# A change to a kernel

A Trainium2 kernel in Tile for eight cores. Each change is traced through the code before it is run; then its result is given, and at the end why.

## The inputs

From the reference program:

~~~python
kernel_name = 'mk_hybrid_d1_jaxref_r8_16f0fa'
~~~

The reference program's inputs, by name, type and shape, before any split over the cores:

~~~text
L0_attn_a_x: bfloat16 [8, 512, 128]
L0_attn_a_in_proj_w: bfloat16 [512, 128]
L0_attn_a_sel_proj_w: bfloat16 [2072, 128]
L0_attn_a_out_proj_w: bfloat16 [128, 512]
L0_attn_a_A_log: bfloat16 [8]
L0_attn_a_dt_bias: bfloat16 [8]
L0_attn_a_rms_weight: bfloat16 [512]
L0_attn_b_in_proj_w: bfloat16 [384, 128]
L0_attn_b_in_proj_b: bfloat16 [384]
L0_attn_b_out_proj_w: bfloat16 [128, 128]
L0_attn_b_out_proj_b: bfloat16 [128]
L0_ffn_weight: bfloat16 [128, 128]
L0_ffn_alpha: bfloat16 [1]
L0_ffn_bias: bfloat16 [128]
~~~

## The kernel

This version passes the check below.

~~~python
import math
import concourse.tile as tile
from concourse import mybir
F32 = mybir.dt.float32
BF16 = mybir.dt.bfloat16
AF = mybir.ActivationFunctionType
OP = mybir.AluOpType
AX = mybir.AxisListType
MM = OP.mult
NPE = 2
LAG = 3
def input_shard_spec() -> dict[str, tuple]:
    return {"L0_attn_a_x": (("core_a", "core_b", "hbm"), None, None)}
def kernel(tc: tile.TileContext, ins: dict, outs: list) -> None:
    nc = tc.nc
    V, S, G, T, Y = nc.vector, nc.scalar, nc.gpsimd, nc.tensor, nc.sync
    out = outs[0]
    x = ins["L0_attn_a_x"]
    win = ins["L0_attn_a_in_proj_w"]
    wsel = ins["L0_attn_a_sel_proj_w"]
    wout = ins["L0_attn_a_out_proj_w"]
    with (
        tc.sbuf_pool(name="sb", bufs=1) as sb,
        tc.sbuf_pool(name="wk", bufs=3) as wk,
        tc.psum_pool(name="pA", bufs=2) as pA,
        tc.psum_pool(name="pB", bufs=2) as pB,
        tc.psum_pool(name="pC", bufs=2) as pC,
        tc.psum_pool(name="pD", bufs=2) as pD,
    ):
        def ps(pool, shape, dtype=F32, name="p"):
            return pool.tile(shape, dtype, name=name, tag="p")
        S.preload_act_table_set("natural_log_exp_and_others")
        xa = sb.tile([128, 4, 128], BF16, name="xa")
        Y.dma_start(out=xa[:], in_=x[0].rearrange("(c p) d -> p c d", p=128))
        ws_n = sb.tile([24, 128], BF16, name="ws_n")
        Y.dma_start(out=ws_n[:], in_=wsel[2048:2072, :])
        dtb = sb.tile([128, 8], BF16, name="dtb")
        G.dma_start(out=dtb[:], in_=ins["L0_attn_a_dt_bias"][:].partition_broadcast(128))
        alog = sb.tile([128, 8], BF16, name="alog")
        G.dma_start(out=alog[:], in_=ins["L0_attn_a_A_log"][:].partition_broadcast(128))
        wu_n = sb.tile([128, 4, 128], BF16, name="wu_n")
        Y.dma_start(out=wu_n[:], in_=win.rearrange("(p b) d -> p b d", b=4))
        wc = sb.tile([128, 4, 2, 128], BF16, name="wc")
        wb = sb.tile([128, 4, 3, 128], BF16, name="wb")
        for hh in range(2):
            pr = slice(hh * 64, hh * 64 + 64)
            Y.dma_start(out=wc[pr], in_=wsel[1024:2048, :].rearrange("(g k i j) d -> k i g j d", k=2, i=64, j=2)[hh])
            Y.dma_start(out=wb[pr, :, 0:2], in_=wsel[0:1024, :].rearrange("(g k i j) d -> k i g j d", k=2, i=64, j=2)[hh])
        wo_n = sb.tile([128, 4, 128], BF16, name="wo_n")
        Y.dma_start(out=wo_n[:], in_=wout.rearrange("o (b p) -> o b p", p=128))
        xr = sb.tile([128, 4, 128], BF16, name="xr")
        Y.dma_start(out=xr[:], in_=x[0].rearrange("(p c) d -> p c d", c=4))
        vecs = sb.tile([8, 128], BF16, name="vecs")
        Y.dma_start(out=vecs[0:4], in_=ins["L0_attn_a_rms_weight"].rearrange("(a b) -> a b", b=128))
        Y.dma_start(out=vecs[4:7], in_=ins["L0_attn_b_in_proj_b"].rearrange("(a b) -> a b", b=128))
        Y.dma_start(out=vecs[7:8], in_=ins["L0_attn_b_out_proj_b"].rearrange("(a b) -> a b", b=128))
        wf_n = sb.tile([128, 128], BF16, name="wf_n")
        Y.dma_start(out=wf_n[:], in_=ins["L0_ffn_weight"][:, :])
        alpha = sb.tile([128, 1], BF16, name="alpha")
        Y.dma_start(out=alpha[:], in_=ins["L0_ffn_alpha"][:].partition_broadcast(128))
        fbias = sb.tile([128, 128], BF16, name="fbias")
        Y.dma_start(out=fbias[:], in_=ins["L0_ffn_bias"][:].partition_broadcast(128))
        bo_b = sb.tile([128, 128], BF16, name="bo_b")
        Y.dma_start(out=bo_b[:], in_=ins["L0_attn_b_out_proj_b"][:].partition_broadcast(128))
        wqkv_n = sb.tile([128, 3, 128], BF16, name="wqkv_n")
        Y.dma_start(out=wqkv_n[:], in_=ins["L0_attn_b_in_proj_w"].rearrange("(p b) d -> p b d", b=3))
        wbo_n = sb.tile([128, 128], BF16, name="wbo_n")
        Y.dma_start(out=wbo_n[:], in_=ins["L0_attn_b_out_proj_w"][:, :])
        onesb = sb.tile([128, 128], BF16, name="onesb")
        V.memset(onesb[:], 1.0)
        eps5 = sb.tile([128, 1], F32, name="eps5")
        V.memset(eps5[:], 1e-5)
        eps6 = sb.tile([128, 1], F32, name="eps6")
        V.memset(eps6[:], 1e-6)
        toff = sb.tile([128, 2, 32], F32, name="toff")
        V.memset(toff[:, 0], 0.0)
        V.memset(toff[:, 1], 0.25)
        TTa = sb.tile([128, 4, 128], BF16, name="TTa")
        V.memset(TTa[:], 0.0)
        TTb = sb.tile([128, 4, 128], BF16, name="TTb")
        V.memset(TTb[:], 0.0)
        idb = sb.tile([128, 128], BF16, name="idb")
        G.affine_select(out=idb[:], in_=onesb[:], pattern=[[-1, 128]], compare_op=OP.is_equal,
                        fill=0.0, base=0, channel_multiplier=1)
        tri = sb.tile([128, 128], BF16, name="tri")
        G.affine_select(out=tri[:], in_=onesb[:], pattern=[[1, 128]], compare_op=OP.is_ge,
                        fill=0.0, base=0, channel_multiplier=-1)
        sh1 = sb.tile([128, 128], BF16, name="sh1")
        G.affine_select(out=sh1[:], in_=onesb[:], pattern=[[-1, 128]], compare_op=OP.is_equal,
                        fill=0.0, base=-1, channel_multiplier=1)
        sh2 = sb.tile([128, 128], BF16, name="sh2")
        G.affine_select(out=sh2[:], in_=onesb[:], pattern=[[-1, 128]], compare_op=OP.is_equal,
                        fill=0.0, base=127, channel_multiplier=128)
        zm = sb.tile([128, 128], BF16, name="zm")
        bigp = sb.tile([128, 128], BF16, name="bigp")
        V.memset(bigp[:], 30000.0)
        G.affine_select(out=zm[:], in_=bigp[:], pattern=[[1, 128]], compare_op=OP.is_gt,
                        fill=0.0, base=0, channel_multiplier=-1)
        G.affine_select(out=zm[:], in_=zm[:], pattern=[[1, 128]], compare_op=OP.is_ge,
                        fill=-30000.0, base=0, channel_multiplier=-1)
        blk0 = sb.tile([128, 16], BF16, name="blk0")
        G.affine_select(out=blk0[:], in_=onesb[:, 0:16], pattern=[[-8, 16]], compare_op=OP.is_ge,
                        fill=0.0, base=0, channel_multiplier=1)
        blk = sb.tile([128, 16], BF16, name="blk")
        G.affine_select(out=blk[:], in_=blk0[:], pattern=[[8, 16]], compare_op=OP.is_ge,
                        fill=0.0, base=7, channel_multiplier=-1)
        oht = sb.tile([128, 8], BF16, name="oht")
        V.tensor_tensor(out=oht[:], in0=idb[:, 0:8], in1=idb[:, 8:16], op=OP.add)
        def layernorm(src, dst):
            st = wk.tile([128, 4, 6], F32, name="bnst")
            mv = wk.tile([128, 4, 2], F32, name="bnmv")
            for c in range(4):
                V.bn_stats(out=st[:, c], in_=src[:, c])
                V.bn_aggr(out=mv[:, c], in_=st[:, c])
            lnv = wk.tile([128, 4], F32, name="lnv")
            S.activation(lnv[:], mv[:, :, 1], AF.Ln, bias=eps5[:])
            rs = wk.tile([128, 4], F32, name="rs")
            S.activation(rs[:], lnv[:], AF.Exp, scale=-0.5)
            for c in range(4):
                V.tensor_scalar(out=dst[:, c], in0=src[:, c], scalar1=mv[:, c, 0:1],
                                scalar2=rs[:, c:c + 1], op0=OP.subtract, op1=MM)
        def transpose4(src, pool):
            p = ps(pool, [128, 4, 128], BF16)
            for c in range(4):
                T.transpose(p[:, c], src[:, c], idb[:])
            return p
        def sm(name, shape=(128, 4, 8), dt=F32):
            return sb.tile(list(shape), dt, name=name)
        bc8 = lambda t: t[:].unsqueeze(1).to_broadcast([128, 4, 8])
        z1 = sb.tile([128, 4, 128], BF16, name="z1")
        layernorm(xa, z1)
        aneg = sm("aneg", (128, 8))
        S.activation(aneg[:], alog[:], AF.Exp)
        wsT = sb.tile([128, 24], BF16, name="wsT")
        p = ps(pD, [128, 24], BF16)
        T.transpose(p[:], ws_n[:], idb[0:24, 0:24])
        S.copy(wsT[:], p[:])
        zT = sb.tile([128, 4, 128], BF16, name="zT")
        p = transpose4(z1, pD)
        V.tensor_copy(zT[:], p[:])
        psc = ps(pA, [128, 4, 24])
        for c in range(4):
            T.matmul(psc[:, c], zT[:, c], wsT[:], start=True, stop=True)
        ex = sm("ex", (128, 2, 4, 8))
        a0 = sm("a0")
        V.tensor_tensor(out=a0[:], in0=psc[:, :, 0:8], in1=bc8(dtb), op=OP.add)
        V.scalar_tensor_tensor(out=ex[:, 0], in0=a0[:], scalar=-1.0, in1=a0[:], op0=MM, op1=OP.min)
        V.tensor_scalar(out=ex[:, 1], in0=psc[:, :, 8:16], scalar1=-1.0, scalar2=80.0, op0=MM, op1=OP.min)
        ee = sm("ee", (128, 2, 4, 8))
        S.activation(ee[:], ex[:], AF.Exp)
        l1 = sm("l1")
        S.activation(l1[:], ee[:, 0], AF.Ln, bias=1.0)
        S.preload_act_table_set("trig_and_small")
        vv = sm("vv", (128, 3, 4, 8))
        V.scalar_tensor_tensor(out=vv[:, 0], in0=a0[:], scalar=0.0, in1=l1[:], op0=OP.max, op1=OP.add)
        V.tensor_tensor(out=vv[:, 1], in0=vv[:, 0], in1=psc[:, :, 16:24], op=MM)
        vh = sm("vh", (128, 2, 3, 4, 8), BF16)
        V.tensor_copy(vh[:, 0, 0:2], vv[:, 0:2])
        V.tensor_tensor(out=vh[:, 1, 0:2], in0=vv[:, 0:2], in1=vh[:, 0, 0:2], op=OP.subtract)
        pcum = ps(pC, [128, 2, 4, 8])
        for k in range(2):
            T.matmul(pcum[:], tri[:], vh[:, k, 0:2], start=(k == 0), stop=False, skip_group_check=True)
        for j in range(1, 4):
            for k in range(2):
                T.matmul(pcum[:, 1, j:4], onesb[:], vh[:, k, 1, 0:4 - j], start=False,
                         stop=(j == 3 and k == 1), skip_group_check=True)
        MAGIC = 12582912.0
        ya = sm("ya", (128, 2, 32))
        V.scalar_tensor_tensor(out=ya[:], in0=pcum[:, 1].rearrange("p c h -> p (c h)").unsqueeze(1).to_broadcast([128, 2, 32]),
                               scalar=1.0 / (2.0 * math.pi), in1=toff[:], op0=MM, op1=OP.add)
        kk = sm("kk", (128, 2, 32))
        V.tensor_scalar(out=kk[:], in0=ya[:], scalar1=MAGIC, scalar2=MAGIC, op0=OP.add, op1=OP.subtract)
        V.tensor_tensor(out=ya[:], in0=ya[:], in1=kk[:], op=OP.subtract)
        S.activation(TTa[:, :, 0:16].rearrange("p c (k h) -> p k c h", k=2),
                     ya[:].rearrange("p k (c h) -> p k c h", c=4), AF.Sin, scale=6.283185)
        S.preload_act_table_set("natural_log_exp_and_others")
        p = transpose4(TTa, pD)
        TRa = sb.tile([128, 4, 128], BF16, name="TRa")
        V.tensor_copy(TRa[:], p[:])
        tdr = nc.dram_tensor("trig_rows", [16, 512], BF16)
        Y.dma_start(out=tdr[:, :], in_=TRa[0:16].rearrange("p c t -> p (c t)"))
        trig = sb.tile([128, 8, 2, 512], BF16, name="trig")
        for h in range(NPE, 8):
            Y.dma_start(out=trig[:, h], in_=tdr[:, :].rearrange("(k h) t -> h k t", k=2)[h].partition_broadcast(128))
        lam = sm("lam")
        V.tensor_scalar(out=lam[:], in0=ee[:, 1], scalar1=1.0, scalar2=None, op0=OP.add)
        V.reciprocal(out=lam[:], in_=lam[:])
        gam = sm("gam")
        V.tensor_tensor(out=gam[:], in0=lam[:], in1=vv[:, 0], op=MM)
        V.tensor_tensor(out=vv[:, 2], in0=vv[:, 0], in1=gam[:], op=OP.subtract)
        V.tensor_copy(vh[:, 0, 2], vv[:, 2])
        V.tensor_tensor(out=vh[:, 1, 2], in0=vv[:, 2], in1=vh[:, 0, 2], op=OP.subtract)
        ptot = ps(pC, [128, 2, 4, 8])
        for k in range(2):
            T.matmul(ptot[:, 0], onesb[:], vh[:, k, 0], start=(k == 0), stop=False, skip_group_check=True)
        for k in range(2):
            T.matmul(ptot[:, 1], sh1[:], vh[:, k, 2], start=False, stop=False, skip_group_check=True)
            T.matmul(ptot[:, 1, 0:3], sh2[:], vh[:, k, 2, 1:4], start=False, stop=(k == 1), skip_group_check=True)
        cumA = sm("cumA")
        V.scalar_tensor_tensor(out=cumA[:], in0=pcum[:, 0], scalar=-1.0, in1=bc8(aneg), op0=MM, op1=MM)
        V.tensor_copy(TTb[:, :, 0:8], cumA[:])
        V.tensor_tensor(out=TTb[:, :, 8:16], in0=cumA[:], in1=TTb[:, :, 0:8], op=OP.subtract)
        p = transpose4(TTb, pD)
        TRb = sb.tile([128, 4, 128], BF16, name="TRb")
        V.tensor_copy(TRb[:], p[:])
        ww = sm("ww", (128, 2, 4, 8))
        V.tensor_tensor(out=ww[:, 0], in0=gam[:], in1=ptot[:, 1], op=OP.add)
        V.tensor_copy(ww[:, 1], gam[:])
        V.tensor_scalar(out=ww[:], in0=ww[:], scalar1=1e-18, scalar2=None, op0=OP.max)
        lw = sm("lw", (128, 2, 4, 8))
        S.activation(lw[:], ww[:], AF.Ln)
        rr = sm("rr")
        V.tensor_tensor(out=rr[:], in0=lw[:, 1], in1=lw[:, 0], op=OP.subtract)
        bs = sm("bs")
        V.tensor_tensor(out=bs[:], in0=lw[:, 0], in1=cumA[:], op=OP.subtract)
        dec = sm("dec", (128, 3, 4, 8))
        V.scalar_tensor_tensor(out=dec[:, 2], in0=ptot[:, 0], scalar=-1.0, in1=bc8(aneg), op0=MM, op1=MM)
        V.tensor_tensor(out=dec[:, 0], in0=dec[:, 2], in1=bs[:], op=OP.add)
        V.tensor_copy(dec[:, 1], cumA[:])
        edec = sm("edec", (128, 3, 4, 8))
        S.activation(edec[:], dec[:], AF.Exp)
        wq = sm("wq", (128, 2, 4, 8))
        V.tensor_tensor(out=wq[:], in0=TTa[:, :, 0:16].rearrange("p c (k h) -> p k c h", k=2),
                        in1=edec[:, 0].unsqueeze(1).to_broadcast([128, 2, 4, 8]), op=MM)
        V.tensor_scalar(out=wb[:, :, 2], in0=wb[:, :, 0], scalar1=-1.0, scalar2=None, op0=MM)
        AT = sb.tile([128, 8, 3, 128], BF16, name="AT")
        for h in range(8):
            g, k = h // 2, (h % 2) * 64
            p = ps(pB, [128, 2, 128])
            T.matmul(p[:], wc[k:k + 64, g, 0], wb[k:k + 64, g, 0:2], start=True, stop=False)
            T.matmul(p[:], wc[k:k + 64, g, 1], wb[k:k + 64, g, 1:3], start=False, stop=True)
            S.copy(AT[:, h, 0:2], p[:])
            V.tensor_scalar(out=AT[:, h, 2], in0=p[:, 1], scalar1=-1.0, scalar2=None, op0=MM)
        wuT = sb.tile([128, 128, 4], BF16, name="wuT")
        p = transpose4(wu_n, pD)
        V.tensor_copy(wuT[:].rearrange("d p b -> d b p"), p[:])
        u = sb.tile([128, 4, 512], BF16, name="u")
        for c in range(4):
            p = ps(pA, [128, 512])
            T.matmul(p[:], zT[:, c], wuT[:].rearrange("d p b -> d (p b)"), start=True, stop=True)
            S.copy(u[:, c], p[:])
        uq = sb.tile([128, 2, 3, 512], BF16, name="uq")
        Q = sb.tile([128, 3, 2, 512], BF16, name="Q")
        for c in range(3):
            for k in range(2):
                G.tensor_tensor(out=uq[:, k, c].rearrange("p (h q) -> p h q", h=8),
                                in0=u[:, c].rearrange("p (h q) -> p h q", h=8),
                                in1=wq[:, k, c].unsqueeze(2).to_broadcast([128, 8, 64]), op=MM)
                p = ps(pA, [128, 512])
                T.matmul(p[:], z1[:, c], uq[:, k, c], start=True, stop=True)
                if c == 0:
                    S.copy(Q[:, c, k], p[:])
                else:
                    tmp = wk.tile([128, 512], F32, name="qtmp")
                    G.tensor_tensor(out=tmp[:].rearrange("p (h q) -> p h q", h=8),
                                    in0=Q[:, c - 1, k].rearrange("p (h q) -> p h q", h=8),
                                    in1=edec[:, 2, c].unsqueeze(2).to_broadcast([128, 8, 64]), op=MM)
                    V.tensor_tensor(out=Q[:, c, k], in0=p[:], in1=tmp[:], op=OP.add)
        yd = sb.tile([128, 4, 8, 64], BF16, name="yd")
        yo = sb.tile([128, 3, 8, 64], BF16, name="yo")
        yT = sb.tile([128, 4, 512], BF16, name="yT")
        yq = sb.tile([128, 4, 512], BF16, name="yq")
        PRs = {}
        def decay(h):
            DM = wk.tile([128, 4, 128], BF16, name="DM")
            for c in range(4):
                V.tensor_scalar(out=DM[:, c], in0=zm[:], scalar1=rr[:, c, h:h + 1], scalar2=0.0,
                                op0=OP.add, op1=OP.min)
            pe = ps(pC, [128, 4, 128])
            T.matmul(pe[:], oht[:, h:h + 1].to_broadcast([128, 128]), TRb[:], start=True, stop=False)
            T.matmul(pe[:], idb[:], DM[:], start=False, stop=True)
            E = wk.tile([128, 4, 128], BF16, name="E")
            for c in range(4):
                S.activation(E[:, c], pe[:, c], AF.Exp, bias=bs[:, c, h:h + 1])
            return E
        def rotate(h):
            zz = wk.tile([128, 2, 4, 128], BF16, name="zz")
            for k in range(2):
                if h < NPE:
                    p = ps(pA, [128, 4, 128])
                    T.matmul(p[:], idb[:, k * 8 + h:k * 8 + h + 1].to_broadcast([128, 128]), TRa[:],
                             start=True, stop=True)
                    V.tensor_tensor(out=zz[:, k], in0=zT[:], in1=p[:], op=MM)
                else:
                    V.tensor_tensor(out=zz[:, k], in0=zT[:], in1=trig[:, h, k].rearrange("p (c t) -> p c t", c=4), op=MM)
            PR = sb.tile([128, 2, 4, 128], BF16, name=f"PR{h}")
            p = ps(pB, [128, 4, 128])
            T.matmul(p[:], AT[:, h, 0], zz[:, 0], start=True, stop=False)
            T.matmul(p[:], AT[:, h, 2], zz[:, 1], start=False, stop=True)
            S.copy(PR[:, 0], p[:])
            p = ps(pB, [128, 4, 128])
            T.matmul(p[:], AT[:, h, 0], zz[:, 1], start=True, stop=False)
            T.matmul(p[:], AT[:, h, 1], zz[:, 0], start=False, stop=True)
            S.copy(PR[:, 1], p[:])
            PRs[h] = PR
            return zz, PR
        def inner(h, zz, PR, E):
            pg = ps(pC, [128, 4, 128])
            for c in range(4):
                T.matmul(pg[:, c], zz[:, 0, c], PR[:, 0, c], start=True, stop=False)
                T.matmul(pg[:, c], zz[:, 1, c], PR[:, 1, c], start=False, stop=True)
            M = wk.tile([128, 4, 128], BF16, name="M")
            V.tensor_tensor(out=M[:], in0=pg[:], in1=E[:], op=MM)
            py = ps(pD, [128, 4, 64])
            for c in range(4):
                T.matmul(py[:, c], M[:, c], u[:, c, h * 64:h * 64 + 64], start=True, stop=True)
            S.copy(yd[:, :, h], py[:])
        def off(h):
            PR = PRs[h]
            py = ps(pA, [128, 3, 64])
            hs = slice(h * 64, h * 64 + 64)
            for c in range(3):
                T.matmul(py[:, c], PR[:, 0, c + 1], Q[:, c, 0, hs], start=True, stop=False)
                T.matmul(py[:, c], PR[:, 1, c + 1], Q[:, c, 1, hs], start=False, stop=True)
            V.tensor_tensor(out=yo[:, :, h], in0=py[:],
                            in1=edec[:, 1, 1:4, h:h + 1].to_broadcast([128, 3, 64]), op=MM)
        def ytrans(b):
            p = ps(pD, [128, 4, 128])
            for c in range(4):
                T.matmul(p[:, c], yd[:, c, 2 * b:2 * b + 2].rearrange("p h q -> p (h q)"), idb[:],
                         start=True, stop=(c == 0), skip_group_check=True)
                if c:
                    T.matmul(p[:, c], yo[:, c - 1, 2 * b:2 * b + 2].rearrange("p h q -> p (h q)"), idb[:],
                             start=False, stop=True, skip_group_check=True)
            V.tensor_copy(yT[:, b].rearrange("p (c t) -> p c t", c=4), p[:])
            if b == 3:
                S.activation(yq[:, b].rearrange("p (c t) -> p c t", c=4), p[:], AF.Square)
            else:
                G.tensor_tensor(out=yq[:, b], in0=yT[:, b], in1=yT[:, b], op=MM)
        for h in range(8 + LAG):
            if h < 8:
                E = decay(h)
                zz, PR = rotate(h)
                inner(h, zz, PR, E)
            if h >= LAG:
                off(h - LAG)
                if (h - LAG) % 2 == 1:
                    ytrans((h - LAG) // 2)
        p = ps(pD, [128, 8], BF16)
        T.transpose(p[:], vecs[:], idb[0:8, 0:8])
        vecT = sb.tile([128, 8], F32, name="vecT")
        V.tensor_copy(vecT[:], p[:])
        p = transpose4(wo_n, pD)
        woT = sb.tile([128, 4, 128], BF16, name="woT")
        for b in range(4):
            V.tensor_scalar(out=woT[:, b], in0=p[:, b], scalar1=vecT[:, b:b + 1], scalar2=None, op0=MM)
        aw = sb.tile([128, 128], F32, name="aw")
        asum = sb.tile([128, 1], F32, name="asum")
        S.activation(aw[:], wf_n[:], AF.Abs, accum_out=asum[:])
        onesf = sb.tile([128, 128], F32, name="onesf")
        G.memset(onesf[:], 1.0)
        p = ps(pD, [128, 1])
        T.matmul(p[:], onesf[:], asum[:], start=True, stop=True)
        thr = sb.tile([128, 2], F32, name="thr")
        V.tensor_scalar(out=thr[:, 0:1], in0=p[:], scalar1=1.0 / 16384.0, scalar2=0.7, op0=MM, op1=MM)
        V.tensor_scalar(out=thr[:, 1:2], in0=thr[:, 0:1], scalar1=-1.0, scalar2=None, op0=MM)
        tn = sb.tile([128, 2, 128], BF16, name="tn")
        V.tensor_scalar(out=tn[:, 0], in0=wf_n[:], scalar1=thr[:, 0:1], scalar2=None, op0=OP.is_gt)
        V.tensor_scalar(out=tn[:, 1], in0=wf_n[:], scalar1=thr[:, 1:2], scalar2=None, op0=OP.is_lt)
        tern = sb.tile([128, 128], BF16, name="tern")
        V.tensor_tensor(out=tern[:], in0=tn[:, 0], in1=tn[:, 1], op=OP.subtract)
        V.tensor_scalar(out=tern[:], in0=tern[:], scalar1=alpha[:], scalar2=None, op0=MM)
        p = ps(pD, [128, 128], BF16)
        T.transpose(p[:], tern[:], idb[:])
        wtT = sb.tile([128, 128], BF16, name="wtT")
        V.tensor_copy(wtT[:], p[:])
        p = ps(pD, [128, 3, 128], BF16)
        for b in range(3):
            T.transpose(p[:, b], wqkv_n[:, b], idb[:])
        wqkvT = sb.tile([128, 128, 3], BF16, name="wqkvT")
        V.tensor_copy(wqkvT[:].rearrange("d p b -> d b p"), p[:])
        wqkvF = wqkvT[:].rearrange("d p b -> d (p b)")
        wvT = sb.tile([128, 8, 16], BF16, name="wvT")
        G.tensor_copy(wvT[:], wqkvF[:, 256:384].rearrange("p (h d) -> p d h", d=8))
        wbo_p = sb.tile([128, 8, 16], BF16, name="wbo_p")
        G.tensor_copy(wbo_p[:], wbo_n[:].rearrange("p (h d) -> p d h", d=8))
        p = ps(pD, [128, 2, 128], BF16)
        T.transpose(p[:, 0], wbo_n[:], idb[:])
        T.transpose(p[:, 1], wbo_p[:].rearrange("p d h -> p (d h)"), idb[:])
        wboT = sb.tile([128, 2, 128], BF16, name="wboT")
        V.tensor_copy(wboT[:], p[:])
        bvb = sb.tile([128, 128], BF16, name="bvb")
        V.tensor_copy(bvb[:], vecT[:, 6:7].to_broadcast([128, 128]))
        p = ps(pD, [128, 128])
        T.matmul(p[:], bvb[:], wboT[:, 0], start=True, stop=True)
        bof = sb.tile([128, 128], F32, name="bof")
        V.tensor_tensor(out=bof[:], in0=p[:], in1=bo_b[:], op=OP.add)
        fb4 = lambda: fbias[:].unsqueeze(1).to_broadcast([128, 4, 128])
        pss = ps(pC, [128, 4])
        pa = ps(pB, [128, 4, 128])
        for b in range(4):
            for c in range(4):
                lw_ = yT[:, b].rearrange("p (t c) -> p c t", c=4)[:, c]
                lq_ = yq[:, b].rearrange("p (t c) -> p c t", c=4)[:, c]
                T.matmul(pa[:, c], lw_, woT[:, b], start=(b == 0 and c == 0), stop=(b == 3 and c == 3), skip_group_check=True)
                T.matmul(pss[:, c:c + 1], lq_, onesb[:, 0:1], start=(b == 0 and c == 0), stop=(b == 3 and c == 3), skip_group_check=True)
        l2 = sb.tile([128, 4], F32, name="l2")
        S.activation(l2[:], pss[:], AF.Ln, bias=eps6[:], scale=1.0 / 512.0)
        r2 = sb.tile([128, 4], F32, name="r2")
        S.activation(r2[:], l2[:], AF.Exp, scale=-0.5)
        x1 = sb.tile([128, 4, 128], F32, name="x1")
        for c in range(4):
            V.scalar_tensor_tensor(out=x1[:, c], in0=pa[:, c], scalar=r2[:, c:c + 1], in1=xr[:, c],
                                   op0=MM, op1=OP.add)
        def ffn(src, dst):
            sbias = wk.tile([128, 4, 128], F32, name="sbias")
            G.tensor_tensor(out=sbias[:], in0=src[:], in1=fb4(), op=OP.add)
            z = wk.tile([128, 4, 128], BF16, name="zf")
            layernorm(src, z)
            p = transpose4(z, pD)
            zt = wk.tile([128, 4, 128], BF16, name="ztf")
            V.tensor_copy(zt[:], p[:])
            p = ps(pA, [128, 4, 128])
            for c in range(4):
                T.matmul(p[:, c], zt[:, c], wtT[:], start=True, stop=True)
            V.tensor_tensor(out=dst[:], in0=p[:], in1=sbias[:], op=OP.add)
        x2 = sb.tile([128, 4, 128], BF16, name="x2")
        ffn(x1, x2)
        x2r = sb.tile([128, 512], BF16, name="x2r")
        grp = [list(range(8))]
        with tc.collective(replica_groups=grp, shared_outs=[x2r[:]], sems=1) as cc:
            (recv,) = cc.sems
            inc = cc.remote_dma_broadcast_einops(
                x2r[:], x2[:].rearrange("p c d -> p (c d)"), remote_sem=recv,
                rearrange="R (S i) f -> S (R i) f")
            cc.wait_inc(recv, inc, acquire=[x2r[:]])
        x2v = x2r[:].rearrange("p (c d) -> p c d", c=4)
        z3 = sb.tile([128, 4, 128], BF16, name="z3")
        layernorm(x2v, z3)
        x2b = sb.tile([128, 4, 128], F32, name="x2b")
        G.tensor_tensor(out=x2b[:], in0=x2v, in1=bof[:].unsqueeze(1).to_broadcast([128, 4, 128]), op=OP.add)
        p = transpose4(z3, pD)
        z3D = sb.tile([128, 8, 2, 64], BF16, name="z3D")
        V.tensor_copy(z3D[:, :, 0].rearrange("p s (c i) -> p c s i", c=4), p[:].rearrange("p c (s i) -> p c s i", s=8))
        S.copy(z3D[:, :, 1].rearrange("p s (c i) -> p c s i", c=4), p[:].rearrange("p c (s i) -> p c s i", s=8))
        qT = sb.tile([128, 4, 128], BF16, name="qT")
        kT = sb.tile([128, 8, 64], BF16, name="kT")
        p = ps(pA, [128, 512])
        T.matmul(p[:], wqkvF[:, 0:128], z3D[:, :, 0], start=True, stop=True)
        S.activation(qT[:].rearrange("p a b -> p (a b)"), p[:], AF.Identity, bias=vecT[:, 4:5])
        p = ps(pA, [128, 512])
        T.matmul(p[:], wqkvF[:, 128:256], z3D[:, :, 0], start=True, stop=True)
        V.tensor_scalar(out=kT[:].rearrange("p a b -> p (a b)"), in0=p[:], scalar1=vecT[:, 5:6], scalar2=None, op0=OP.add)
        v = sb.tile([128, 8, 128], BF16, name="v")
        for half in range(2):
            p = ps(pB, [128, 4, 128])
            for q in range(4):
                s = half * 4 + q
                T.matmul(p[:, q], z3D[:, s].rearrange("p a b -> p (a b)"),
                         wvT[:], start=True, stop=True)
            S.copy(v[:, half * 4:half * 4 + 4], p[:])
        psS = ps(pC, [128, 4, 8, 16])
        for j in range(4):
            pr = wk.tile([128, 8, 2, 64], BF16, name="pr", bufs=4)
            V.tensor_tensor(out=pr[:], in0=qT[:, j].rearrange("p (a b) -> p a b", a=2).unsqueeze(1).to_broadcast([128, 8, 2, 64]),
                            in1=kT[:].unsqueeze(2).to_broadcast([128, 8, 2, 64]), op=MM)
            for s in range(8):
                T.matmul(psS[:, j, s], pr[:, s].rearrange("p a b -> p (a b)"), blk[:], start=True, stop=True)
        mx = sb.tile([128, 4, 16], F32, name="mx")
        V.tensor_reduce(out=mx[:], in_=psS[:].rearrange("p j s h -> p j h s"), axis=AX.X, op=OP.max)
        sd = sb.tile([128, 4, 8, 16], F32, name="sd")
        V.tensor_tensor(out=sd[:], in0=psS[:], in1=mx[:].unsqueeze(2).to_broadcast([128, 4, 8, 16]), op=OP.subtract)
        es = sb.tile([128, 4, 8, 16], BF16, name="es")
        S.activation(es[:], sd[:], AF.Exp, scale=1.0 / math.sqrt(8.0))
        psum = ps(pB, [128, 4, 16])
        for s in range(8):
            T.matmul(psum[:], idb[:], es[:, :, s], start=(s == 0), stop=(s == 7))
        rsum = sb.tile([128, 4, 16], F32, name="rsum")
        V.reciprocal(out=rsum[:], in_=psum[:])
        rsb = sb.tile([128, 4, 16], BF16, name="rsb")
        V.tensor_copy(rsb[:], rsum[:])
        pb = sb.tile([128, 4, 8, 16], BF16, name="pb")
        V.tensor_tensor(out=pb[:], in0=es[:], in1=rsb[:].unsqueeze(2).to_broadcast([128, 4, 8, 16]), op=MM)
        pT = ps(pD, [128, 4, 128])
        for j in range(4):
            pv = wk.tile([128, 8, 8, 16], BF16, name="pv", bufs=4)
            V.tensor_tensor(out=pv[:], in0=v[:].rearrange("p s (d h) -> p s d h", d=8),
                            in1=pb[:, j].unsqueeze(2).to_broadcast([128, 8, 8, 16]), op=MM)
            for s in range(8):
                T.matmul(pT[:, j], pv[:, s].rearrange("p d h -> p (d h)"), idb[:], start=(s == 0), stop=(s == 7))
        aT = sb.tile([128, 4, 8, 16], BF16, name="aT")
        S.copy(aT[:].rearrange("p c s i -> p s c i"), pT[:].rearrange("p j (s c i) -> p (j s) c i", s=2, c=4))
        p = ps(pA, [128, 4, 128])
        for c in range(4):
            T.matmul(p[:, c], aT[:, c].rearrange("p s i -> p (s i)"), wboT[:, 1], start=True, stop=True)
        x3 = sb.tile([128, 4, 128], F32, name="x3")
        V.tensor_tensor(out=x3[:], in0=p[:], in1=x2b[:], op=OP.add)
        x4 = sb.tile([128, 4, 128], BF16, name="x4")
        ffn(x3, x4)
        every = sb.tile([128, 8, 512], BF16, name="every")
        with tc.collective(replica_groups=grp, shared_outs=[every[:]], sems=1) as cc:
            (recv,) = cc.sems
            inc = cc.remote_dma_broadcast_einops(
                every[:], x4[:].rearrange("p c d -> p (c d)"), remote_sem=recv, repeat="R p f -> S p R f")
            cc.wait_inc(recv, inc, acquire=[every[:]])
        for s in range(8):
            eng = (Y, S)[s % 2]
            eng.dma_start(out=out[s].rearrange("(r i c) d -> i r (c d)", r=8, i=16),
                          in_=every[s * 16:(s + 1) * 16])
~~~

## The check

Each version is built for the chip and then run in the instruction-level simulator with its race detector on. The run must end, and the outputs must be finite and agree with the reference within bounds. A version can fail by a data race, a semaphore race, a deadlock, NaN or inf, wrong values, a read of memory that it has not written, or a refusal by the build. The simulator fills memory that was never written with NaN and refuses most reads of bytes that still belong to an earlier tile. Tile gives a tile its slot at its first write; tiles of one tag take their slots in the order in which the code first writes them, while other ready work may be reordered; a deadlock over slots is found when the kernel is built.

## Change 1, to the kernel above

~~~diff
--- before.py
+++ after.py
@@ -91,12 +91,10 @@
         sh2 = sb.tile([128, 128], BF16, name="sh2")
         G.affine_select(out=sh2[:], in_=onesb[:], pattern=[[-1, 128]], compare_op=OP.is_equal,
                         fill=0.0, base=127, channel_multiplier=128)
-        zm = sb.tile([128, 128], BF16, name="zm")
-        bigp = sb.tile([128, 128], BF16, name="bigp")
-        V.memset(bigp[:], 30000.0)
-        G.affine_select(out=zm[:], in_=bigp[:], pattern=[[1, 128]], compare_op=OP.is_gt,
-                        fill=0.0, base=0, channel_multiplier=-1)
-        G.affine_select(out=zm[:], in_=zm[:], pattern=[[1, 128]], compare_op=OP.is_ge,
+        um = sb.tile([128, 128], BF16, name="um")
+        zerob = sb.tile([128, 128], BF16, name="zerob")
+        V.memset(zerob[:], 0.0)
+        G.affine_select(out=um[:], in_=zerob[:], pattern=[[1, 128]], compare_op=OP.is_ge,
                         fill=-30000.0, base=0, channel_multiplier=-1)
         blk0 = sb.tile([128, 16], BF16, name="blk0")
         G.affine_select(out=blk0[:], in_=onesb[:, 0:16], pattern=[[-8, 16]], compare_op=OP.is_ge,
@@ -106,6 +104,13 @@
                         fill=0.0, base=7, channel_multiplier=-1)
         oht = sb.tile([128, 8], BF16, name="oht")
         V.tensor_tensor(out=oht[:], in0=idb[:, 0:8], in1=idb[:, 8:16], op=OP.add)
+        ohd = sb.tile([128, 8], BF16, name="ohd")
+        V.tensor_copy(ohd[:, 0:2], oht[:, 0:2])
+        V.tensor_tensor(out=ohd[:, 2:8], in0=oht[:, 2:8], in1=oht[:, 0:6], op=OP.subtract)
+        pEs = [ps(pA, [128, 4, 128], name=f"pE{k}") for k in range(2)]
+        for k in range(2):
+            T.matmul(pEs[k][:], idb[:], um[:].unsqueeze(1).to_broadcast([128, 4, 128]), start=True, stop=False,
+                     skip_group_check=True)
         def layernorm(src, dst):
             st = wk.tile([128, 4, 6], F32, name="bnst")
             mv = wk.tile([128, 4, 2], F32, name="bnmv")
@@ -136,9 +141,11 @@
         T.transpose(p[:], ws_n[:], idb[0:24, 0:24])
         S.copy(wsT[:], p[:])
         zT = sb.tile([128, 4, 128], BF16, name="zT")
-        p = transpose4(z1, pD)
+        p = ps(pD, [128, 4, 128], BF16)
+        for c in range(4):
+            ztr = T.transpose(p[:, c], z1[:, c], idb[:])
         V.tensor_copy(zT[:], p[:])
-        psc = ps(pA, [128, 4, 24])
+        psc = ps(pD, [128, 4, 24])
         for c in range(4):
             T.matmul(psc[:, c], zT[:, c], wsT[:], start=True, stop=True)
         ex = sm("ex", (128, 2, 4, 8))
@@ -150,7 +157,6 @@
         S.activation(ee[:], ex[:], AF.Exp)
         l1 = sm("l1")
         S.activation(l1[:], ee[:, 0], AF.Ln, bias=1.0)
-        S.preload_act_table_set("trig_and_small")
         vv = sm("vv", (128, 3, 4, 8))
         V.scalar_tensor_tensor(out=vv[:, 0], in0=a0[:], scalar=0.0, in1=l1[:], op0=OP.max, op1=OP.add)
         V.tensor_tensor(out=vv[:, 1], in0=vv[:, 0], in1=psc[:, :, 16:24], op=MM)
@@ -173,7 +179,10 @@
         V.tensor_tensor(out=ya[:], in0=ya[:], in1=kk[:], op=OP.subtract)
         S.activation(TTa[:, :, 0:16].rearrange("p c (k h) -> p k c h", k=2),
                      ya[:].rearrange("p k (c h) -> p k c h", c=4), AF.Sin, scale=6.283185)
-        S.preload_act_table_set("natural_log_exp_and_others")
+        reload = S.preload_act_table_set("natural_log_exp_and_others")
+        tc.keep_in_program_order(reload)
+        rest = tc.issue_after(reload.ins)
+        rest.__enter__()
         p = transpose4(TTa, pD)
         TRa = sb.tile([128, 4, 128], BF16, name="TRa")
         V.tensor_copy(TRa[:], p[:])
@@ -203,81 +212,81 @@
         p = transpose4(TTb, pD)
         TRb = sb.tile([128, 4, 128], BF16, name="TRb")
         V.tensor_copy(TRb[:], p[:])
-        ww = sm("ww", (128, 2, 4, 8))
-        V.tensor_tensor(out=ww[:, 0], in0=gam[:], in1=ptot[:, 1], op=OP.add)
-        V.tensor_copy(ww[:, 1], gam[:])
+        ww = sm("ww")
+        V.tensor_tensor(out=ww[:], in0=gam[:], in1=ptot[:, 1], op=OP.add)
+        nd = sm("nd")
         V.tensor_scalar(out=ww[:], in0=ww[:], scalar1=1e-18, scalar2=None, op0=OP.max)
-        lw = sm("lw", (128, 2, 4, 8))
+        lw = sm("lw")
         S.activation(lw[:], ww[:], AF.Ln)
-        rr = sm("rr")
-        V.tensor_tensor(out=rr[:], in0=lw[:, 1], in1=lw[:, 0], op=OP.subtract)
+        V.tensor_tensor(out=nd[:], in0=gam[:], in1=ww[:], op=OP.subtract)
         bs = sm("bs")
-        V.tensor_tensor(out=bs[:], in0=lw[:, 0], in1=cumA[:], op=OP.subtract)
+        V.tensor_tensor(out=bs[:], in0=lw[:], in1=cumA[:], op=OP.subtract)
         dec = sm("dec", (128, 3, 4, 8))
         V.scalar_tensor_tensor(out=dec[:, 2], in0=ptot[:, 0], scalar=-1.0, in1=bc8(aneg), op0=MM, op1=MM)
         V.tensor_tensor(out=dec[:, 0], in0=dec[:, 2], in1=bs[:], op=OP.add)
         V.tensor_copy(dec[:, 1], cumA[:])
         edec = sm("edec", (128, 3, 4, 8))
         S.activation(edec[:], dec[:], AF.Exp)
-        wq = sm("wq", (128, 2, 4, 8))
+        wq = sm("wq", (128, 2, 4, 8), BF16)
         V.tensor_tensor(out=wq[:], in0=TTa[:, :, 0:16].rearrange("p c (k h) -> p k c h", k=2),
                         in1=edec[:, 0].unsqueeze(1).to_broadcast([128, 2, 4, 8]), op=MM)
+        etot = sm("etot", dt=BF16)
+        V.tensor_copy(etot[:], edec[:, 2])
         V.tensor_scalar(out=wb[:, :, 2], in0=wb[:, :, 0], scalar1=-1.0, scalar2=None, op0=MM)
         AT = sb.tile([128, 8, 3, 128], BF16, name="AT")
-        for h in range(8):
-            g, k = h // 2, (h % 2) * 64
-            p = ps(pB, [128, 2, 128])
-            T.matmul(p[:], wc[k:k + 64, g, 0], wb[k:k + 64, g, 0:2], start=True, stop=False)
-            T.matmul(p[:], wc[k:k + 64, g, 1], wb[k:k + 64, g, 1:3], start=False, stop=True)
-            S.copy(AT[:, h, 0:2], p[:])
-            V.tensor_scalar(out=AT[:, h, 2], in0=p[:, 1], scalar1=-1.0, scalar2=None, op0=MM)
-        wuT = sb.tile([128, 128, 4], BF16, name="wuT")
+        with tc.issue_after(ztr.ins):
+            for h in range(8):
+                g, k = h // 2, (h % 2) * 64
+                p = ps(pB, [128, 2, 128])
+                T.matmul(p[:], wc[k:k + 64, g, 0], wb[k:k + 64, g, 0:2], start=True, stop=False)
+                T.matmul(p[:], wc[k:k + 64, g, 1], wb[k:k + 64, g, 1:3], start=False, stop=True)
+                S.copy(AT[:, h, 0:2], p[:])
+                V.tensor_scalar(out=AT[:, h, 2], in0=p[:, 1], scalar1=-1.0, scalar2=None, op0=MM)
+        wuT = sb.tile([128, 4, 128], BF16, name="wuT")
         p = transpose4(wu_n, pD)
-        V.tensor_copy(wuT[:].rearrange("d p b -> d b p"), p[:])
+        V.tensor_copy(wuT[:], p[:])
         u = sb.tile([128, 4, 512], BF16, name="u")
-        for c in range(4):
-            p = ps(pA, [128, 512])
-            T.matmul(p[:], zT[:, c], wuT[:].rearrange("d p b -> d (p b)"), start=True, stop=True)
+        def uproj(c):
+            p = ps(pC, [128, 512])
+            T.matmul(p[:], zT[:, c], wuT[:].rearrange("d b p -> d p b"), start=True, stop=True)
             S.copy(u[:, c], p[:])
         uq = sb.tile([128, 2, 3, 512], BF16, name="uq")
         Q = sb.tile([128, 3, 2, 512], BF16, name="Q")
-        for c in range(3):
+        h8 = lambda ap: ap.rearrange("p (h q) -> p h q", h=8)
+        def qstate(c):
             for k in range(2):
-                G.tensor_tensor(out=uq[:, k, c].rearrange("p (h q) -> p h q", h=8),
-                                in0=u[:, c].rearrange("p (h q) -> p h q", h=8),
+                V.tensor_tensor(out=h8(uq[:, k, c]), in0=h8(u[:, c]),
                                 in1=wq[:, k, c].unsqueeze(2).to_broadcast([128, 8, 64]), op=MM)
-                p = ps(pA, [128, 512])
-                T.matmul(p[:], z1[:, c], uq[:, k, c], start=True, stop=True)
-                if c == 0:
-                    S.copy(Q[:, c, k], p[:])
-                else:
-                    tmp = wk.tile([128, 512], F32, name="qtmp")
-                    G.tensor_tensor(out=tmp[:].rearrange("p (h q) -> p h q", h=8),
-                                    in0=Q[:, c - 1, k].rearrange("p (h q) -> p h q", h=8),
-                                    in1=edec[:, 2, c].unsqueeze(2).to_broadcast([128, 8, 64]), op=MM)
-                    V.tensor_tensor(out=Q[:, c, k], in0=p[:], in1=tmp[:], op=OP.add)
+                p = ps(pC, [128, 512])
+                T.matmul(p[:], z1[:, c], uq[:, k, c], start=True, stop=(c == 0))
+                if c:
+                    tmp = wk.tile([128, 512], BF16, name="qtmp")
+                    V.tensor_tensor(out=h8(tmp[:]), in0=h8(Q[:, c - 1, k]),
+                                    in1=etot[:, c].unsqueeze(2).to_broadcast([128, 8, 64]), op=MM)
+                    T.matmul(p[:], idb[:], tmp[:], start=False, stop=True)
+                S.copy(Q[:, c, k], p[:])
         yd = sb.tile([128, 4, 8, 64], BF16, name="yd")
         yo = sb.tile([128, 3, 8, 64], BF16, name="yo")
         yT = sb.tile([128, 4, 512], BF16, name="yT")
         yq = sb.tile([128, 4, 512], BF16, name="yq")
         PRs = {}
         def decay(h):
-            DM = wk.tile([128, 4, 128], BF16, name="DM")
-            for c in range(4):
-                V.tensor_scalar(out=DM[:, c], in0=zm[:], scalar1=rr[:, c, h:h + 1], scalar2=0.0,
-                                op0=OP.add, op1=OP.min)
-            pe = ps(pC, [128, 4, 128])
-            T.matmul(pe[:], oht[:, h:h + 1].to_broadcast([128, 128]), TRb[:], start=True, stop=False)
-            T.matmul(pe[:], idb[:], DM[:], start=False, stop=True)
+            pe = pEs[h % 2]
+            T.matmul(pe[:], ohd[:, h:h + 1].to_broadcast([128, 128]), TRb[:], start=False, stop=True,
+                     skip_group_check=True)
             E = wk.tile([128, 4, 128], BF16, name="E")
             for c in range(4):
                 S.activation(E[:, c], pe[:, c], AF.Exp, bias=bs[:, c, h:h + 1])
+            DG = wk.tile([128, 4, 128], BF16, name="DG")
+            G.tensor_tensor(out=DG[:], in0=idb[:].unsqueeze(1).to_broadcast([128, 4, 128]),
+                            in1=nd[:, :, h:h + 1].to_broadcast([128, 4, 128]), op=MM)
+            G.tensor_tensor(out=E[:], in0=E[:], in1=DG[:], op=OP.add)
             return E
         def rotate(h):
             zz = wk.tile([128, 2, 4, 128], BF16, name="zz")
             for k in range(2):
                 if h < NPE:
-                    p = ps(pA, [128, 4, 128])
+                    p = ps(pC, [128, 4, 128])
                     T.matmul(p[:], idb[:, k * 8 + h:k * 8 + h + 1].to_broadcast([128, 128]), TRa[:],
                              start=True, stop=True)
                     V.tensor_tensor(out=zz[:, k], in0=zT[:], in1=p[:], op=MM)
@@ -307,7 +316,7 @@
             S.copy(yd[:, :, h], py[:])
         def off(h):
             PR = PRs[h]
-            py = ps(pA, [128, 3, 64])
+            py = ps(pD, [128, 3, 64])
             hs = slice(h * 64, h * 64 + 64)
             for c in range(3):
                 T.matmul(py[:, c], PR[:, 0, c + 1], Q[:, c, 0, hs], start=True, stop=False)
@@ -331,7 +340,12 @@
             if h < 8:
                 E = decay(h)
                 zz, PR = rotate(h)
+                if h == 0:
+                    for c in range(4):
+                        uproj(c)
                 inner(h, zz, PR, E)
+            if 0 < h < 4:
+                qstate(h - 1)
             if h >= LAG:
                 off(h - LAG)
                 if (h - LAG) % 2 == 1:
@@ -497,3 +511,4 @@
             eng = (Y, S)[s % 2]
             eng.dma_start(out=out[s].rearrange("(r i c) d -> i r (c d)", r=8, i=16),
                           in_=every[s * 16:(s + 1) * 16])
+        rest.__exit__(None, None, None)
~~~

### Trace

1. The diff in its order.
- `zm`/`bigp` become `um` (0 on and above the diagonal, -30000 below) and `zerob`.
- New `ohd` [128,8]. New `pEs`: two [128,4,128] F32 tiles from `pA`, tag "p", preloaded with `um` by a matmul.
- `transpose4(z1, pD)` is written out so that `ztr` is bound. `psc` moves from `pA` to `pD`.
- The trig preload goes. The later preload is named `reload`, given to `keep_in_program_order`, and opens `issue_after` until the end of the kernel.
- `ww` and `lw` shrink to [128,4,8]. `rr` goes and `nd` comes. `wq` becomes BF16, and `etot` is a BF16 copy of `edec[:, 2]`.
- The AT loop sits inside `issue_after(ztr.ins)`. `wuT` becomes [128,4,128].
- The `u` and `Q` loops become `uproj(c)` and `qstate(c)` with `pC` tiles. `tmp` is BF16 and is added by a matmul.
- `decay` accumulates into `pEs[h % 2]` and adds a diagonal `DG` on GpSimd. `rotate` uses `pC`, `off` uses `pD`.
- The head loop calls `uproj` at h=0 and `qstate(h - 1)` at h=1,2,3. `rest.__exit__` ends the kernel.

2. The mask. `pattern=[[1, 128]]`, `channel_multiplier=-1`, `is_ge` keeps `zerob` where t - s >= 0 and fills -30000 elsewhere. The old DM was min(zm + rr, 0): 0 above, min(rr, 0) on the diagonal, about -30000 below. So `um` differs only on the diagonal, which step 5 takes up. `zerob` is set by `V.memset(zerob[:], 0.0)` before its read. GpSimd touches only SBUF here.

3. Are the running sums in `pEs` right? `oht[:, h]` has ones at partitions h and 8+h, where `TRb` holds the high and low parts of `cumA` for head h. `ohd[:, 0:2] = oht[:, 0:2]`, and `ohd[:, 2:8] = oht[:, 2:8] - oht[:, 0:6]`. Bank 0: h=0 gives um + c0; h=2 adds c2 - c0, giving um + c2; h=6 gives um + c6. Bank 1 does the same for 1,3,5,7. On kept entries the base is 0, so cancellation costs only fp32 rounding of small sums (`cumA` runs within a chunk of 128). Below the diagonal -30000 is coarse, but the exp is still 0. The contents are right at every head.

4. Do the accumulation bits hold across heads? The Trainium skill's PSUM page states that `first_mm` clears bits for the whole 2 KiB bank over the written quadrants, and that a matmul without it adds where the bit is set. Each pE is 4*128*4 = 2048 bytes, one bank, 128 partitions. The preload has `start=True` over all 512 columns, and the later ones have `start=False`. Nothing else may start a group in those banks while they live: `psc`, `u`, `Q`, `rotate` and `off` have all left `pA`. The next `pA` tile is `p = ps(pA, [128, 4, 128])` in `ffn(x1, x2)`, after head 7. ScalarE reads do not alter bits. For h=2 the matmul must follow the four `S.activation(E[:, c], pe[:, c], ...)` of h=0: same tile, a write after read that the dependency tracking orders. The stop flag changes nothing in the chip.

5. The diagonal. E at s=t is exp(c + log ww - c) = ww, and `nd = gam - ww` is computed after the clamp, so E + DG = gam; the old value was exp(lw0 + rr) = gam. Rounding: E and DG are bf16, so the error is some 2^-9 of `ww` rather than of `gam`. Where the decay is weak, `ww` is the size of the neighbouring weights, which already carry that error. Off the diagonal, DG = 0*nd = 0 with `nd` finite. `G.tensor_tensor(out=E[:], in0=E[:], in1=DG[:])` runs in place over the whole tile, and `M` reads E afterwards. Both Pool operations keep to each core's own partitions, so the warning on cross-core stale reads does not apply. Both write bf16 from SBUF inputs, as the removed `uq` product did with F32 `wq`.

6. Names removed: `bigp` was read only by the removed mask lines, `zm` by those and in `decay`, `DM` and `rr` only in `decay`; `lw[:, 1]` and `ww[:, 1]` only for `rr`. `edec[:, 2]` is now read through `etot`, written before `qstate`. `edec[:, 1]` is still read in `off`. No stale name remains.

7. `wuT` is [d, b, p] copied straight from the transposes. The moving operand `"d b p -> d p b"` walks p then b, so column p*4+b as before; the count is 512. A 3-D moving operand against a 2-D output already stands in `T.matmul(p[:], wqkvF[:, 0:128], z3D[:, :, 0], ...)`, and a permutation needs no merged dimension. Only the stride is slower.

8. `qstate`: for c=0 the group is one matmul, start and stop. For c=1 it is z1ᵀuq with `start=True, stop=False`, then `idb` times `tmp` with `stop=True`, so p = new + Q[0]*etot, as the old VectorE add. `wq`, `etot` and `tmp` are rounded to bf16, each about 0.2 to 0.4 percent, beside `uq` and `Q` which already were. Would that exceed the bounds? The decay chain is two products long, then the output passes normalisation and residuals; the growth is small.

9. Is each `u` and `Q` ready? `uproj(0..3)` is written at h=0 before `inner(0)`, which reads `u[:, c, ...]`. `qstate(0),(1),(2)` come at h=1,2,3. The first `off(0)` is at h=3, written after `qstate(2)` in that trip, and reads `Q[:, 0..2]`. The order closes this.

10. Slot cycles. `pC` in writing order: pcum, ptot, two for `rotate(0)`, four for `uproj`, pg(0), two for `rotate(1)`, pg(1), two for `qstate(0)`, then pg(2) and so on. pcum is freed by `cumA`; ptot by `ww` and `dec[:, 2]`; each later one by a copy or product needing only earlier work. pg(0) needs PR(0), made in `pB`, and M(0) needs E(0) from `pA`. `pD`: wsT, zT, psc, TTa, TTb, wu, py... psc is freed by `vv[:, 1]`, which needs l1 but no later `pD` tile. The TTb transposes may wait for it safely. `off` and `ytrans` take turns, and yo is evacuated before `ytrans` reads it. `E` and `DG` have three slots, and head 3 waits for M(0). No cycle.

11. Ordering edges. Every later ACT instruction is placed behind `reload`, itself after Sin. Does anything before Sin need a later ACT result? Sin needs `ya`, pcum, `vh`, `vv`, `l1`, `ee`: all ACT work written earlier. AT copies now wait for Sin, and the AT matmuls, behind `ztr`, fill `pB` only, which nothing before Sin uses. `ztr` is the last z1 transpose and depends on none of these. The edges only point backwards. The block also spans the collectives, whose ready signals `issue_after` exempts. What the two calls return, beyond `.ins`, is not shown.

12. Removing the trig preload: the Trainium skill's ScalarE page says a back-end pass puts a load before any activation that needs one, so Sin is not left with the wrong set; `reload` then restores the log/exp set.

13. Space: DM and DG trade evenly, `qtmp` halves, and `wq`, `ww` and `lw` shrink. SBUF does not grow. PSUM stays at eight banks.

14. Weighing. No certain fault is left. The riskiest access is the long-lived accumulation in `pEs`, closed by `ohd[:, 2:8] = oht[:, 2:8] - oht[:, 0:6]` and by the absence of any other `pA` tile before `ffn`. The residual risks are the bf16 rounding of the diagonal and state path, and the ordering calls. The forecast is a pass.

Verdict before the run: it passes the check (chance of passing: 84 in 100).

### Result

The version passed the check.

## Why change 1 passed

A near version deadlocked:

~~~text
concourse.bass_interp.DeadlockException: Deadlock detected!
Tile p_221 (needed by I-222, InstMatmult from kernel.py::150) is waiting for a slot of tag 'p' (without tag= or offset=, a tile's tag is its name) of pool 'pA' (bufs=2); all of that tag's slots are held by pE0_185, pE1_186.
Tile p_329 (needed by I-330, InstMatmult from kernel.py::241) is waiting for a slot of tag 'p' (without tag= or offset=, a tile's tag is its name) of pool 'pB' (bufs=2); all of that tag's slots are held by p_319, p_324.
If the tiles on a line above must be live at the same time, raise bufs= for their tag or give some of them another tag.
[cut]
~~~

From that version to this one:

~~~diff
--- before.py
+++ after.py
@@ -146,5 +146,5 @@
             ztr = T.transpose(p[:, c], z1[:, c], idb[:])
         V.tensor_copy(zT[:], p[:])
-        psc = ps(pA, [128, 4, 24])
+        psc = ps(pD, [128, 4, 24])
         for c in range(4):
             T.matmul(psc[:, c], zT[:, c], wsT[:], start=True, stop=True)
~~~

The easiest place to break was the pair of `pA` slots. `pEs` takes both (`bufs=2`, tag "p") at the preload matmuls, and they stay held until the `E` activations of heads 6 and 7, so any other `pA` tile first written in between must not be needed by those heads.

In the near version `psc = ps(pA, [128, 4, 24])` is such a tile. Its matmul waits for a slot held by `pE0_185` and `pE1_186`. The heads that would free them read `TRb`, and the chain `cumA`, `pcum`, `vh`, `vv` leads back to `psc`. That is the message's first line, and Tile found the cycle while building.

The second line likely follows from it. The third AT tile waits in `pB` because the `S.copy` that frees a slot is placed behind `reload`, which follows Sin, which needs `ya`, `pcum` and so `psc`.

Here `psc = ps(pD, [128, 4, 24])` uses a pool whose slots turn over: `psc` is released after `vv[:, 1]`, which needs no later `pD` tile. `u`, `Q` and `rotate` draw from `pC` and `off` from `pD`, so the next `pA` tile is in `ffn(x1, x2)`. The slot rule comes from the message and the check's text.

On a chip. No chip run of this version is shown, and a pass in the simulator leaves that open.

The trace in hindsight. The forecast was right. Step 10 decided it for slots, with step 4's list of tiles that "have all left `pA`". Step 4 gave that list only to protect the accumulation bits, and step 10 walked `pC` and `pD` without walking `pA`, so the cycle through `psc`, `TRb` and both held slots was never spelled out.

Step 5 has one false figure, "some 2^-9 of `ww`": bf16 has eight significant bits, so one rounding can reach 2^-8, the 0.4 percent that step 8 itself uses.

The pass settles that the bf16 state path and the diagonal stay within the bounds. It also settles that the `issue_after` and `keep_in_program_order` calls, whose internals are not printed, close no cycle.

To carry over. When tiles are made to live across a loop and fill every slot of a pool tag, list each other tile of that tag first written after them and before their last use, and check that none is needed for that use to happen.
